# A change to a kernel

A Trainium2 kernel in Tile. Each change is traced through the code before it is run; then its result is given, and at the end why.

## The inputs

From the reference program:

~~~python
kernel_name = 'mk_conv_preact_d1_conv_nchw256_8b64b0'
def setup_inputs(seed: int = 0):
    np.random.seed(seed)
    _w = jnp.asarray
    def _rec_inputs():
        import jax
        import jax.numpy as jnp
        _gk = jax.random.key(seed)
        x = 7.22e-05 + 1 * jax.random.normal(jax.random.fold_in(_gk, 1), (32, 256, 32, 32), jnp.float32)
        return x
    x = _rec_inputs()
    def _L0_conv_setup():
        import jax, jax.numpy as jnp
        import numpy as np
        N_HEADS = 8
        EMBED_C = 256
        OUT_C = 256
        MASK_CENTER = True
        def _to_multihead(t):
            B, C, S = t.shape
            return jnp.transpose(t.reshape(B, N_HEADS, C // N_HEADS, S), (0, 1, 3, 2))
        key = jax.random.key(seed)
        ks = jax.random.split(key, 5)
        B, C, H, W = (32, 256, 32, 32)
        x = jax.random.normal(ks[0], (B, C, H, W), dtype=jnp.float32)
        s = 1.0 / np.sqrt(C)
        q_w = jax.random.normal(ks[1], (EMBED_C, C), dtype=jnp.float32) * s
        q_b = jax.random.normal(ks[2], (EMBED_C,), dtype=jnp.float32) * s
        kv_w = jax.random.normal(ks[3], (EMBED_C + OUT_C, C), dtype=jnp.float32) * s
        kv_b = jax.random.normal(ks[4], (EMBED_C + OUT_C,), dtype=jnp.float32) * s
        return {'x': x, 'q_w': q_w, 'q_b': q_b, 'kv_w': kv_w, 'kv_b': kv_b}
    _L0_conv_all = _L0_conv_setup()
    _L0_conv_in = {k: v for k, v in _L0_conv_all.items() if k in ('q_w', 'q_b', 'kv_w', 'kv_b', )}
    del _L0_conv_all
    return {
        "x": x,
        "L0_conv_q_w": _L0_conv_in["q_w"],
        "L0_conv_q_b": _L0_conv_in["q_b"],
        "L0_conv_kv_w": _L0_conv_in["kv_w"],
        "L0_conv_kv_b": _L0_conv_in["kv_b"],
    }
~~~

## The kernel

This version passes the check below.

~~~python
import math
from contextlib import ExitStack
import concourse.bass as bass
import concourse.tile as tile
from concourse import mybir
from concourse.masks import make_identity
from concourse._compat import with_exitstack
F32 = mybir.dt.float32
I32 = mybir.dt.int32
AF = mybir.ActivationFunctionType
ALU = mybir.AluOpType
AX = mybir.AxisListType
ENG = mybir.EngineType
PSUM = bass.MemoryType.PSUM
P = 128
HD = 32
CPG = 8
HALF = 512
MASKED = -10000.0
LOWEST = -1.0e30
SUM_MIN = 1.0e-20
SUM_MAX = 1.0e20
ROW = 64
LAG = 2
@with_exitstack
def tile_norm_attention_residual(
    ctx: ExitStack,
    tc: tile.TileContext,
    x: bass.AP,
    q_w: bass.AP,
    q_b: bass.AP,
    kv_w: bass.AP,
    kv_b: bass.AP,
    out: bass.AP,
):
    nc = tc.nc
    B, C, H, W = x.shape
    S = H * W
    NG = C // P
    NB = S // P
    NH = S // HALF
    BPH = HALF // P
    SCALE = 1.0 / math.sqrt(HD)
    const = ctx.enter_context(tc.tile_pool(name="const", bufs=1))
    x_in = x.rearrange("b (g p) h w -> b p g (h w)", p=P)
    x_out = out.rearrange("b (g p) h w -> b p g (h w)", p=P)
    ident = const.tile([P, P], F32, name="ident")
    make_identity(nc, ident)
    ones = const.tile([P, 1], F32, name="ones")
    nc.gpsimd.memset(ones, 1.0)
    power = const.tile([P, NG], F32, name="power")
    nc.gpsimd.memset(power, -0.5)
    pick = const.tile([P, HD], F32, name="pick")
    nc.gpsimd.memset(pick, 1.0)
    avg = const.tile([P, P // CPG, CPG], F32, name="avg")
    nc.gpsimd.memset(avg, 1.0 / CPG)
    nc.gpsimd.affine_select(
        out=avg, in_=avg, pattern=[[-CPG, P // CPG], [0, CPG]],
        compare_op=ALU.is_ge, fill=0.0, base=0, channel_multiplier=1,
    )
    nc.gpsimd.affine_select(
        out=avg, in_=avg, pattern=[[CPG, P // CPG], [0, CPG]],
        compare_op=ALU.is_ge, fill=0.0, base=CPG - 1, channel_multiplier=-1,
    )
    avg = avg.rearrange("p a b -> p (a b)")
    in_range = const.tile([P, ROW], F32, name="in_range")
    nc.gpsimd.memset(in_range, 1.0)
    eps = const.tile([P, 1], F32, name="eps")
    nc.gpsimd.memset(eps, 1e-5)
    wT = const.tile([P, NG, 3 * C], F32, name="wT")
    qk_bias = const.tile([P, 2, NG], F32, name="qk_bias")
    v_bias_col = const.tile([P, NG], F32, name="v_bias_col")
    v_bias = const.tile([P, C], F32, name="v_bias")
    def load_weights():
        with tc.tile_pool(name="wload", bufs=3) as wload, tc.tile_pool(name="ps_w", bufs=2, space=PSUM) as ps_w:
            wns = [wload.tile([P, NG, C], F32, tag="wn", name=f"wn_{n}") for n in range(3)]
            for wn, w in zip(wns, (q_w, kv_w[0:C], kv_w[C : 2 * C])):
                nc.scalar.dma_start(out=wn, in_=w.rearrange("(o p) c -> p o c", p=P))
            nc.scalar.dma_start(out=qk_bias[:, 0, :], in_=q_b.rearrange("(g p) -> p g", p=P))
            nc.scalar.dma_start(out=qk_bias[:, 1, :], in_=kv_b[0:C].rearrange("(g p) -> p g", p=P))
            nc.scalar.dma_start(out=v_bias_col, in_=kv_b[C : 2 * C].rearrange("(g p) -> p g", p=P))
            nc.scalar.dma_start(out=v_bias, in_=kv_b[C : 2 * C].rearrange("(o c) -> o c", o=1).broadcast_to([P, C]))
            nc.gpsimd.tensor_scalar_mul(qk_bias[:, 0, :], qk_bias[:, 0, :], SCALE)
            for n, wn in enumerate(wns):
                for cc in range(NG):
                    pt = ps_w.tile([P, C], F32, tag="pt", name=f"wt_{n}_{cc}")
                    for o in range(NG):
                        nc.tensor.transpose(pt[:, o * P : (o + 1) * P], wn[:, o, cc * P : (cc + 1) * P], ident)
                    nc.scalar.copy(wT[:, cc, n * C : (n + 1) * C], pt)
    def unshifted():
        live = {}
        xpool = tc.alloc_tile_pool(name="xpool", bufs=4)
        def load(b):
            live["x", b] = xpool.tile([P, NG, S], F32, tag="x", name=f"x_{b}")
            for g in range(NG):
                nc.sync.dma_start(out=live["x", b][:, g, :], in_=x_in[b, :, g, :])
        for b in range(min(2, B)):
            load(b)
        load_weights()
        work = tc.alloc_tile_pool(name="work", bufs=2)
        qkpool = tc.alloc_tile_pool(name="qkpool", bufs=4)
        epool = tc.alloc_tile_pool(name="epool", bufs=4)
        small = tc.alloc_tile_pool(name="small", bufs=2)
        dram = tc.alloc_tile_pool(name="dram", bufs=2, space=bass.MemoryType.DRAM)
        ps_s = tc.alloc_tile_pool(name="ps_s", bufs=3, space=PSUM)
        ps_o = tc.alloc_tile_pool(name="ps_o", bufs=1, space=PSUM)
        ps_m = tc.alloc_tile_pool(name="ps_m", bufs=1, space=PSUM)
        pools = [xpool, work, qkpool, epool, small, dram, ps_s, ps_o, ps_m]
        def misc(name):
            return ps_m.tile([P, HALF], F32, tag="misc", name=name)
        def product(out, lhsT, rhs, start=True, stop=True):
            for c in range(P // HD):
                part = slice(HD * c, HD * (c + 1))
                nc.tensor.matmul(
                    out[part], lhsT=lhsT[:, part], rhs=rhs, start=start, stop=stop, skip_group_check=True
                )
        def norm_channels(b, g):
            if g == 0:
                live["mv", b] = small.tile([P, NG, 2], F32, tag="mv", name=f"mv_{b}")
            st = small.tile([P, NH, 6], F32, tag="st", name=f"st_{b}_{g}")
            for c in range(NH):
                nc.vector.bn_stats(st[:, c, :], live["x", b][:, g, c * HALF : (c + 1) * HALF])
            nc.vector.bn_aggr(live["mv", b][:, g, :], st)
        def norm_mean(b):
            mv = live["mv", b]
            pm = misc(f"pm_{b}")
            product(pm[:, :NG], avg, mv[:, :, 0])
            mean = small.tile([P, NG], F32, tag="mean", name=f"mean_{b}")
            nc.scalar.copy(mean, pm[:, :NG])
            live["mean", b] = mean
        def norm_deviation(b):
            mv, mean = live["mv", b], live["mean", b]
            dev = small.tile([P, NG], F32, tag="dev", name=f"dev_{b}")
            nc.vector.tensor_sub(dev, mv[:, :, 0], mean)
            nc.vector.tensor_mul(dev, dev, dev)
            nc.vector.tensor_add(dev, dev, mv[:, :, 1])
            live["dev", b] = dev
        def norm_variance(b):
            pv = misc(f"pv_{b}")
            product(pv[:, :NG], avg, live.pop(("dev", b)))
            rstd = small.tile([P, NG], F32, tag="rstd", name=f"rstd_{b}")
            nc.scalar.activation(rstd, pv[:, :NG], AF.Identity, bias=eps)
            live["rstd", b] = rstd
        def norm_rstd(b):
            nc.gpsimd.tensor_tensor(live["rstd", b], live["rstd", b], power, ALU.pow)
        def norm_apply(b, cols):
            if cols.start == 0:
                live["xn", b] = work.tile([P, NG, S], F32, tag="xn", name=f"xn_{b}")
            mean, rstd = live["mean", b], live["rstd", b]
            for g in range(NG):
                nc.vector.tensor_scalar(
                    live["xn", b][:, g, cols], live["x", b][:, g, cols],
                    mean[:, g : g + 1], rstd[:, g : g + 1], ALU.subtract, ALU.mult,
                )
        def project_qk(b, g, n, hf):
            key = ("qk"[n], b, g)
            if hf == 0:
                live[key] = qkpool.tile([P, S], F32, tag="qk"[n], name=f"{'qk'[n]}_{b}_{g}")
            cols = slice(hf * HALF, (hf + 1) * HALF)
            pp = misc(f"pp_{b}_{g}_{n}_{hf}")
            for cc in range(NG):
                product(
                    pp, wT[:, cc, n * C + g * P : n * C + (g + 1) * P], live["xn", b][:, cc, cols],
                    start=cc == 0, stop=cc == NG - 1,
                )
            nc.scalar.activation(
                live[key][:, cols], pp, AF.Identity, bias=qk_bias[:, n, g : g + 1], scale=(SCALE, 1.0)[n],
            )
        def project_v(b, n):
            if n == 0:
                live["v", b] = work.tile([P, NB, C], F32, tag="v", name=f"v_{b}")
            pp = misc(f"ppv_{b}_{n}").rearrange("p (s c) -> p s c", c=C)
            for s in range(2):
                for cc in range(NG):
                    product(
                        pp[:, s, :], live["xn", b][:, cc, (2 * n + s) * P : (2 * n + s + 1) * P],
                        wT[:, cc, 2 * C : 3 * C], start=cc == 0, stop=cc == NG - 1,
                    )
            nc.scalar.copy(live["v", b][:, 2 * n : 2 * n + 2, :], pp)
        def projections(b):
            qk = [[lambda g=g, hf=hf, n=n: project_qk(b, g, n, hf) for n in range(2)] for g in range(NG) for hf in range(NH)]
            v = [lambda n=n: project_v(b, n) for n in range(NB // 2)]
            return qk[0] + v[:1] + qk[1] + v[1:3] + qk[2] + v[3:] + qk[3]
        def blocks(hf, k):
            d = k - hf * BPH
            own = slice(max(d, 0) * P, HALF)
            if d == 1:
                return [(k, own, own), (k + 2, slice(0, P), slice(HALF - P, HALF))]
            return [(k, own, own)]
        def scores(b, g, hf, k):
            q, kk = live["q", b, g], live["k", b, g]
            d = k - hf * BPH
            tag = "e0" if k == 0 else "e"
            e = epool.tile([P, 4, HALF], F32, tag=tag, bufs=3 if k == 0 else None, name=f"{tag}_{b}_{g}_{hf}_{k}")
            pairs = [ps_s.tile([P, 2, HALF], F32, tag="sT", name=f"sT_{b}_{g}_{hf}_{k}_{a}") for a in range(2)]
            for kb, cols, of in blocks(hf, k):
                for j in range(4):
                    rows = slice(HD * j, HD * (j + 1))
                    nc.tensor.matmul(
                        pairs[j // 2][:, j % 2, cols], lhsT=kk[rows, kb * P : (kb + 1) * P],
                        rhs=q[rows, hf * HALF + of.start : hf * HALF + of.stop],
                        start=True, stop=True, skip_group_check=True,
                    )
            c0 = 2 * P if d == 2 else 0
            for a in range(2):
                nc.scalar.activation(e[:, 2 * a : 2 * a + 2, c0:], pairs[a][:, :, c0:], AF.Exp)
            if d >= 0:
                n = 2 if d == 1 else 1
                diagonal = e[:, :, c0 : c0 + n * P].rearrange("p j (n q) -> p j n q", q=P)
                nc.gpsimd.affine_select(
                    out=diagonal, in_=diagonal, pattern=[[0, 4], [0, n], [1, P]],
                    compare_op=ALU.is_gt, fill=0.0, base=0, channel_multiplier=-1,
                )
                if k == 0:
                    nc.gpsimd.memset(e[0:1, :, 0:1], 1.0)
            live["e", b, g, hf, k] = e
        def values(b, g, hf, k):
            last = k == hf * BPH + 2
            e = live.pop(("e", b, g, hf, k))
            if k == 0:
                live["acc"] = ps_o.tile([P, HALF], F32, tag="acc", name=f"acc_{b}_{g}_{hf}")
                live["sum", b, g, hf] = e
            acc, total = live["acc"], live["sum", b, g, hf]
            for kb, cols, of in blocks(hf, k):
                for j in range(4):
                    h = 4 * g + j
                    nc.tensor.matmul(
                        acc[HD * j : HD * (j + 1), of], lhsT=live["v", b][:, kb, h * HD : (h + 1) * HD],
                        rhs=e[:, j, cols], start=k == 0, stop=last, skip_group_check=True,
                    )
                if k:
                    nc.vector.tensor_add(total[:, :, of], total[:, :, of], e[:, :, cols])
            if last:
                if (g, hf) == (0, 0):
                    live["num", b] = work.tile([P, NG, S], F32, tag="num", name=f"num_{b}")
                nc.scalar.copy(live["num", b][:, g, hf * HALF : (hf + 1) * HALF], acc)
        def sums(b, g, hf):
            n = NH * g + hf
            total = live.pop(("sum", b, g, hf))
            pd = misc(f"pd_{b}_{n}")
            for j in range(4):
                nc.tensor.matmul(
                    pd[HD * j : HD * (j + 1), :], lhsT=pick, rhs=total[:, j, :],
                    start=True, stop=True, skip_group_check=True,
                )
            den = small.tile([P, HALF], F32, tag="den", name=f"den_{b}_{n}")
            nc.scalar.copy(den, pd)
            live["pd", b] = pd
            if n == 0:
                live["sums", b] = dram.tile([4, 4, HALF], F32, tag="sums", name=f"sums_{b}")
            nc.sync.dma_start(out=live["sums", b][n], in_=den[::HD, :])
        def spread_rows(t):
            return t.rearrange("n j (r c) -> (n j r) c", c=ROW)
        def gather(b, ns):
            if ns.start == 0:
                live["rows", b] = small.tile([P, ROW], F32, tag="rows", name=f"rows_{b}")
            part = slice(ns.start * HD, ns.stop * HD)
            nc.sync.dma_start(out=live["rows", b][part], in_=spread_rows(live["sums", b])[part])
        def check_sums(b, ns):
            part = slice(ns.start * HD, ns.stop * HD)
            rows, ok = live["rows", b][part], in_range[part]
            nc.vector.scalar_tensor_tensor(ok, rows, SUM_MIN, ok, ALU.is_ge, ALU.mult)
            nc.vector.scalar_tensor_tensor(ok, rows, SUM_MAX, ok, ALU.is_le, ALU.mult)
        def invert(b, ns):
            part = slice(ns.start * HD, ns.stop * HD)
            inv = small.tile([P, ROW], F32, tag="inv", name=f"inv_{b}")
            nc.vector.reciprocal(inv[part], live["rows", b][part])
            live["inv", b] = dram.tile([4, 4, HALF], F32, tag="inv", name=f"inverses_{b}")
            nc.sync.dma_start(out=spread_rows(live["inv", b])[part], in_=inv[part])
            live["rb", b] = work.tile([P, NG, S], F32, tag="rb", name=f"rb_{b}")
            for n in ns:
                g, hf = divmod(n, NH)
                nc.sync.dma_start(
                    out=live["rb", b][:, g, hf * HALF : (hf + 1) * HALF],
                    in_=live["inv", b][n].unsqueeze(1).broadcast_to([4, HD, HALF]),
                )
        def finish(b, n, within=slice(0, HALF)):
            g, hf = divmod(n, NH)
            cols = slice(hf * HALF + within.start, hf * HALF + within.stop)
            num, rb, xt = live["num", b], live["rb", b], live["x", b]
            nc.vector.tensor_mul(rb[:, g, cols], num[:, g, cols], rb[:, g, cols])
            nc.vector.scalar_tensor_tensor(
                rb[:, g, cols], rb[:, g, cols], v_bias_col[:, g : g + 1], xt[:, g, cols], ALU.add, ALU.add
            )
            if cols.start == 0:
                nc.vector.tensor_copy(rb[:, g, 0:1], xt[:, g, 0:1])
            nc.sync.dma_start(out=x_out[b, :, g, cols], in_=rb[:, g, cols])
        def finish_last(b):
            g, hf = NG - 1, NH - 1
            for c in range(2):
                within = slice(c * HALF // 2, (c + 1) * HALF // 2)
                nc.vector.reciprocal(
                    live["rb", b][:, g, hf * HALF + within.start : hf * HALF + within.stop], live["pd", b][:, within]
                )
                finish(b, 3, within)
        per = [(g, hf, k) for g in range(NG) for hf in range(NH) for k in range(hf * BPH + 3)]
        steps = [(b, *s) for b in range(B) for s in per]
        N = len(per)
        at, after = {}, {}
        def when(i, f, where=at):
            where.setdefault(i, []).append(f)
        def prepare(b, whens):
            both = [slice(hf * HALF, (hf + 1) * HALF) for hf in range(NH)]
            for n, f in zip(whens, (
                lambda: norm_channels(b, 0), lambda: norm_channels(b, 1), lambda: norm_mean(b),
                lambda: norm_deviation(b), lambda: norm_variance(b), lambda: norm_rstd(b),
                lambda: norm_apply(b, both[0]), lambda: norm_apply(b, both[1]),
            )):
                if n is None:
                    f()
                else:
                    when(n, f)
        PROJECT = (-6, -5, -3, -2, -1, 1, 4, 5, 7, 8, 9, 11)
        PREPARE = (-36, -35, -30, -28, -20, -19, -18, -18)
        SUMS = LAG + 2
        FINISH = (N + 11, N + 12, N + 14, N + 15)
        every = range(4)
        with tc.manual_schedule(engines={ENG.PE, ENG.Activation, ENG.DVE, ENG.Pool}):
            prepare(0, [None] * 8)
            for n, f in zip((None, None, 0, 0, 1, 1) + PROJECT[6:], projections(0)):
                if n is None:
                    f()
                else:
                    when(n, f)
            if B > 1:
                prepare(1, (None, None, 2, 4, 6, 7, 8, 9))
            for b in range(B):
                first, last = b * N, b == B - 1
                if b >= 1:
                    for n, f in zip(PROJECT, projections(b)):
                        when(first + n, f)
                if b >= 2:
                    when(max(first - 2 * N - 2, 0), lambda b=b: load(b))
                    prepare(b, [first + n for n in PREPARE])
                for s, (g, hf, k) in enumerate(per):
                    if k == hf * BPH + 2:
                        n = first + s + (LAG if last and s == N - 1 else SUMS)
                        when(n, lambda b=b, g=g, hf=hf: sums(b, g, hf), after)
                if not last:
                    when(first + N + 4, lambda b=b: gather(b, every))
                    when(first + N + 6, lambda b=b: check_sums(b, every))
                    when(first + N + 6, lambda b=b: invert(b, every))
                    for n in every:
                        when(first + FINISH[n], lambda b=b, n=n: finish(b, n))
                else:
                    when(first + N - 4, lambda b=b: gather(b, every[:3]), after)
                    when(first + N - 2, lambda b=b: check_sums(b, every[:3]))
                    when(first + N - 2, lambda b=b: invert(b, every[:3]))
                    for n in every[:3]:
                        when(first + N + n - 1, lambda b=b, n=n: finish(b, n))
                    when(first + N + LAG, lambda b=b: gather(b, every[3:]))
                    when(first + N + LAG, lambda b=b: finish_last(b))
                    when(first + N + LAG, lambda b=b: check_sums(b, every[3:]))
            for i in range(max(max(at), max(after), len(steps) + LAG) + 1):
                if i < len(steps):
                    scores(*steps[i])
                for f in at.get(i, ()):
                    f()
                if LAG <= i < len(steps) + LAG:
                    values(*steps[i - LAG])
                for f in after.get(i, ()):
                    f()
            worst = const.tile([P, 1], F32, name="worst")
            nc.vector.tensor_reduce(worst, in_range, AX.X, ALU.min)
            pc = misc("pc")
            nc.tensor.matmul(pc[0:1, 0:1], lhsT=worst, rhs=ones, start=True, stop=True)
            outside = const.tile([1, 1], I32, name="outside")
            nc.vector.tensor_scalar(outside, pc[0:1, 0:1], -1.0, float(P), ALU.mult, ALU.add)
        for p in reversed(pools):
            p.release()
        return outside
    def shifted():
        with ExitStack() as inner:
            pool = inner.enter_context(tc.tile_pool(name="g_pool", bufs=1))
            rows = inner.enter_context(tc.tile_pool(name="g_rows", bufs=2))
            ps_a = inner.enter_context(tc.tile_pool(name="g_ps_a", bufs=2, space=PSUM))
            ps_b = inner.enter_context(tc.tile_pool(name="g_ps_b", bufs=2, space=PSUM))
            ps_c = inner.enter_context(tc.tile_pool(name="g_ps_c", bufs=2, space=PSUM))
            masked_bias = pool.tile([P, 1], F32, name="masked_bias")
            nc.gpsimd.memset(masked_bias, MASKED)
            hidden_i = pool.tile([P, NB], I32, name="hidden_i")
            nc.gpsimd.iota(hidden_i, pattern=[[-P, NB]], base=S, channel_multiplier=-1)
            hidden = pool.tile([P, NB], F32, name="hidden")
            nc.vector.tensor_copy(hidden, hidden_i)
            mask = pool.tile([P, P], F32, name="mask")
            nc.gpsimd.memset(mask, 0.0)
            nc.gpsimd.affine_select(
                out=mask, in_=mask, pattern=[[-1, P]],
                compare_op=ALU.is_gt, fill=LOWEST, base=0, channel_multiplier=1,
            )
            with tc.For_i(0, B, 1) as b:
                xt = pool.tile([P, NG, S], F32, name="g_x")
                nc.sync.dma_start(out=xt, in_=x_in[bass.ds(b, 1)].rearrange("o p g s -> p (o g) s"))
                mv = rows.tile([P, NG, 2], F32, name="g_mv")
                for g in range(NG):
                    st = rows.tile([P, NH, 6], F32, name="g_st")
                    for c in range(NH):
                        nc.vector.bn_stats(st[:, c, :], xt[:, g, c * HALF : (c + 1) * HALF])
                    nc.vector.bn_aggr(mv[:, g, :], st)
                pm = ps_c.tile([P, HALF], F32, tag="c", name="g_pm")
                nc.tensor.matmul(pm[:, :NG], lhsT=avg, rhs=mv[:, :, 0], start=True, stop=True)
                mean = rows.tile([P, NG], F32, name="g_mean")
                nc.vector.tensor_copy(mean, pm[:, :NG])
                dev = rows.tile([P, NG], F32, name="g_dev")
                nc.vector.tensor_sub(dev, mv[:, :, 0], mean)
                nc.vector.tensor_mul(dev, dev, dev)
                nc.vector.tensor_add(dev, dev, mv[:, :, 1])
                pv = ps_c.tile([P, HALF], F32, tag="c", name="g_pv")
                nc.tensor.matmul(pv[:, :NG], lhsT=avg, rhs=dev, start=True, stop=True)
                rstd = rows.tile([P, NG], F32, name="g_rstd")
                nc.vector.tensor_scalar_add(rstd, pv[:, :NG], 1e-5)
                nc.gpsimd.tensor_tensor(rstd, rstd, power, ALU.pow)
                xn = pool.tile([P, NG, S], F32, name="g_xn")
                for g in range(NG):
                    nc.vector.tensor_scalar(
                        xn[:, g, :], xt[:, g, :], mean[:, g : g + 1], rstd[:, g : g + 1], ALU.subtract, ALU.mult
                    )
                v = pool.tile([P, NB, C], F32, name="g_v")
                for k in range(NB):
                    pp = ps_c.tile([P, HALF], F32, tag="c", name="g_ppv")
                    for cc in range(NG):
                        nc.tensor.matmul(
                            pp[:, :C], lhsT=xn[:, cc, k * P : (k + 1) * P], rhs=wT[:, cc, 2 * C : 3 * C],
                            start=cc == 0, stop=cc == NG - 1,
                        )
                    nc.vector.tensor_add(v[:, k, :], pp[:, :C], v_bias)
                y = pool.tile([P, NG, S], F32, name="g_y")
                for g in range(NG):
                    qk = []
                    for n in range(2):
                        t = pool.tile([P, S], F32, name=f"g_{'qk'[n]}")
                        for hf in range(NH):
                            pp = ps_c.tile([P, HALF], F32, tag="c", name="g_pp")
                            for cc in range(NG):
                                nc.tensor.matmul(
                                    pp, lhsT=wT[:, cc, n * C + g * P : n * C + (g + 1) * P],
                                    rhs=xn[:, cc, hf * HALF : (hf + 1) * HALF], start=cc == 0, stop=cc == NG - 1,
                                )
                            nc.scalar.activation(
                                t[:, hf * HALF : (hf + 1) * HALF], pp, AF.Identity,
                                bias=qk_bias[:, n, g : g + 1], scale=(SCALE, 1.0)[n],
                            )
                        qk.append(t)
                    q, kk = qk
                    for i in range(NB):
                        n_k = (i + 1) * P
                        acc = ps_c.tile([P, HALF], F32, tag="c", name="g_acc")
                        for j in range(4):
                            part = slice(HD * j, HD * (j + 1))
                            h = 4 * g + j
                            sc = ps_a.tile([P, S], F32, tag="sc", name="g_sc")
                            for k0 in range(0, n_k, HALF):
                                k1 = min(k0 + HALF, n_k)
                                nc.tensor.matmul(
                                    sc[:, k0:k1], lhsT=q[part, i * P : (i + 1) * P], rhs=kk[part, k0:k1],
                                    start=True, stop=True,
                                )
                            diagonal = sc[:, i * P : n_k]
                            nc.vector.tensor_add(diagonal, diagonal, mask)
                            shift = rows.tile([P, 1], F32, name="g_shift")
                            nc.vector.tensor_reduce(shift, sc[:, :n_k], AX.X, ALU.max)
                            nc.vector.tensor_scalar(shift, shift, -1.0, -MASKED, ALU.mult, ALU.min)
                            rest = rows.tile([P, 1], F32, name="g_rest")
                            nc.scalar.activation(rest, shift, AF.Exp, bias=masked_bias)
                            nc.vector.tensor_mul(rest, rest, hidden[:, i : i + 1])
                            e = rows.tile([P, S], F32, name="g_e")
                            total = rows.tile([P, 1], F32, name="g_total")
                            nc.scalar.activation(e[:, :n_k], sc[:, :n_k], AF.Exp, bias=shift, accum_out=total)
                            nc.vector.tensor_add(total, total, rest)
                            nc.vector.reciprocal(total, total)
                            nc.vector.tensor_scalar(e[:, :n_k], e[:, :n_k], total, None, ALU.mult)
                            eT = rows.tile([P, NB, P], F32, name="g_eT")
                            for k in range(i + 1):
                                pt = ps_b.tile([P, P], F32, tag="pt", name="g_pt")
                                nc.tensor.transpose(pt, e[:, k * P : (k + 1) * P], ident)
                                nc.vector.tensor_copy(eT[:, k, :], pt)
                            for k in range(i + 1):
                                nc.tensor.matmul(
                                    acc[part, :P], lhsT=v[:, k, h * HD : (h + 1) * HD], rhs=eT[:, k, :],
                                    start=k == 0, stop=k == i, skip_group_check=True,
                                )
                        cols = slice(i * P, n_k)
                        nc.vector.tensor_add(y[:, g, cols], xt[:, g, cols], acc[:, :P])
                nc.sync.dma_start(out=x_out[bass.ds(b, 1)].rearrange("o p g s -> p (o g) s"), in_=y)
    outside = unshifted()
    again = nc.values_load(outside[0:1, 0:1], min_val=0, max_val=P)
    with tc.If(again > 0):
        shifted()
_INS = ["x", "L0_conv_q_w", "L0_conv_q_b", "L0_conv_kv_w", "L0_conv_kv_b"]
def kernel(**inputs):
    import numpy as _np
    import concourse.bacc as _bacc
    import concourse.tile as _tile
    from concourse import mybir as _mybir
    from concourse.bass_utils import run_bass_kernel_spmd as _run
    nc = _bacc.Bacc("TRN2", target_bir_lowering=False, num_devices=1)
    arrays, args = {}, []
    for name in _INS:
        a = _np.ascontiguousarray(inputs[name])
        arrays[f"in_{name}_dram"] = a
        args.append(nc.dram_tensor(f"in_{name}_dram", a.shape, _mybir.dt.from_np(a.dtype), kind="ExternalInput").ap())
    shape = inputs["x"].shape
    args.append(nc.dram_tensor("out_0_dram", shape, _mybir.dt.float32, kind="ExternalOutput").ap())
    with _tile.TileContext(nc) as tc:
        tile_norm_attention_residual(tc, *args)
    r = _run(nc, [arrays], core_ids=[0])
    return r.results[0]["out_0_dram"]
~~~

## The check

Each version is built for the chip and then run in the instruction-level simulator with its race detector on. The run must end, and the outputs must be finite and agree with the reference within bounds. A version can fail by a data race, a semaphore race, a deadlock, NaN or inf, wrong values, a read of memory that it has not written, or a refusal by the build. The simulator fills memory that was never written with NaN and refuses most reads of bytes that still belong to an earlier tile. Tile gives a tile its slot at its first write; tiles of one tag take their slots in the order in which the code first writes them, while other ready work may be reordered; a deadlock over slots is found when the kernel is built.

## Change 1, to the kernel above

~~~diff
--- before.py
+++ after.py
@@ -20,8 +20,8 @@
 LOWEST = -1.0e30
 SUM_MIN = 1.0e-20
 SUM_MAX = 1.0e20
+HALFBANK = HALF // 2
 ROW = 64
-LAG = 2
 @with_exitstack
 def tile_norm_attention_residual(
     ctx: ExitStack,
@@ -98,8 +98,8 @@
             load(b)
         load_weights()
         work = tc.alloc_tile_pool(name="work", bufs=2)
-        qkpool = tc.alloc_tile_pool(name="qkpool", bufs=4)
-        epool = tc.alloc_tile_pool(name="epool", bufs=4)
+        qkpool = tc.alloc_tile_pool(name="qkpool", bufs=3)
+        epool = tc.alloc_tile_pool(name="epool", bufs=3)
         small = tc.alloc_tile_pool(name="small", bufs=2)
         dram = tc.alloc_tile_pool(name="dram", bufs=2, space=bass.MemoryType.DRAM)
         ps_s = tc.alloc_tile_pool(name="ps_s", bufs=3, space=PSUM)
@@ -181,54 +181,74 @@
             qk = [[lambda g=g, hf=hf, n=n: project_qk(b, g, n, hf) for n in range(2)] for g in range(NG) for hf in range(NH)]
             v = [lambda n=n: project_v(b, n) for n in range(NB // 2)]
             return qk[0] + v[:1] + qk[1] + v[1:3] + qk[2] + v[3:] + qk[3]
-        def blocks(hf, k):
+        def piece(g, hf, k, part=None):
             d = k - hf * BPH
-            own = slice(max(d, 0) * P, HALF)
             if d == 1:
-                return [(k, own, own), (k + 2, slice(0, P), slice(HALF - P, HALF))]
-            return [(k, own, own)]
-        def scores(b, g, hf, k):
-            q, kk = live["q", b, g], live["k", b, g]
-            d = k - hf * BPH
-            tag = "e0" if k == 0 else "e"
-            e = epool.tile([P, 4, HALF], F32, tag=tag, bufs=3 if k == 0 else None, name=f"{tag}_{b}_{g}_{hf}_{k}")
-            pairs = [ps_s.tile([P, 2, HALF], F32, tag="sT", name=f"sT_{b}_{g}_{hf}_{k}_{a}") for a in range(2)]
-            for kb, cols, of in blocks(hf, k):
-                for j in range(4):
-                    rows = slice(HD * j, HD * (j + 1))
-                    nc.tensor.matmul(
-                        pairs[j // 2][:, j % 2, cols], lhsT=kk[rows, kb * P : (kb + 1) * P],
-                        rhs=q[rows, hf * HALF + of.start : hf * HALF + of.stop],
-                        start=True, stop=True, skip_group_check=True,
-                    )
-            c0 = 2 * P if d == 2 else 0
+                blocks = [(k, slice(P, HALF), slice(P, HALF)), (k + 2, slice(0, P), slice(3 * P, HALF))]
+            elif d == 2:
+                blocks = [(k, slice(0, HALFBANK), slice(HALFBANK, HALF))]
+            elif part is not None:
+                blocks = [(k, slice(0, HALFBANK), slice(part * HALFBANK, (part + 1) * HALFBANK))]
+            else:
+                blocks = [(k, slice(0, HALF), slice(0, HALF))]
+            return g, hf, k, part, tuple(blocks)
+        def scores_of(pc, pair, j, name):
+            b, (g, hf, k, part, blocks) = pc
+            rows = slice(HD * j, HD * (j + 1))
+            for kb, cols, of in blocks:
+                ins = nc.tensor.matmul(
+                    pair[:, cols], lhsT=live["k", b, g][rows, kb * P : (kb + 1) * P],
+                    rhs=live["q", b, g][rows, hf * HALF + of.start : hf * HALF + of.stop],
+                    start=True, stop=True, skip_group_check=True,
+                )
+            return ins
+        def mask(pc, e):
+            g, hf, k, part, blocks = pc
+            if k < hf * BPH:
+                return
+            n = len(blocks)
+            diagonal = e[:, :, : n * P].rearrange("p j (n q) -> p j n q", q=P)
+            nc.gpsimd.affine_select(
+                out=diagonal, in_=diagonal, pattern=[[0, 4], [0, n], [1, P]],
+                compare_op=ALU.is_gt, fill=0.0, base=0, channel_multiplier=-1,
+            )
+            if k == 0:
+                nc.gpsimd.memset(e[0:1, :, 0:1], 1.0)
+        def scores(b, full, half):
+            tag = "e0" if full[2] == 0 else "e"
+            name = f"{b}_{full[0]}_{full[1]}_{full[2]}"
+            e = epool.tile([P, 4, HALF], F32, tag=tag, name=f"{tag}_{name}")
+            eh = epool.tile([P, 4, HALFBANK], F32, tag="eh", bufs=4, name=f"eh_{name}")
+            pairs = [ps_s.tile([P, 2, HALF], F32, tag="sT", name=f"sT_{name}_{a}") for a in range(3)]
+            short = pairs[2].rearrange("p bank (n q) -> p bank n q", n=2)
+            for j in (2, 3):
+                scores_of((b, half), short[:, j % 2, 1, :], j, name)
+            for j in range(4):
+                scores_of((b, full), pairs[j // 2][:, j % 2, :], j, name)
+            for j in range(2):
+                scores_of((b, half), short[:, j, 0, :], j, name)
             for a in range(2):
-                nc.scalar.activation(e[:, 2 * a : 2 * a + 2, c0:], pairs[a][:, :, c0:], AF.Exp)
-            if d >= 0:
-                n = 2 if d == 1 else 1
-                diagonal = e[:, :, c0 : c0 + n * P].rearrange("p j (n q) -> p j n q", q=P)
-                nc.gpsimd.affine_select(
-                    out=diagonal, in_=diagonal, pattern=[[0, 4], [0, n], [1, P]],
-                    compare_op=ALU.is_gt, fill=0.0, base=0, channel_multiplier=-1,
-                )
-                if k == 0:
-                    nc.gpsimd.memset(e[0:1, :, 0:1], 1.0)
-            live["e", b, g, hf, k] = e
-        def values(b, g, hf, k):
-            last = k == hf * BPH + 2
-            e = live.pop(("e", b, g, hf, k))
-            if k == 0:
+                nc.scalar.activation(e[:, 2 * a : 2 * a + 2, :], pairs[a], AF.Exp)
+            nc.scalar.activation(eh.rearrange("p (n bank) q -> p bank n q", n=2), short, AF.Exp)
+            mask(full, e)
+            mask(half, eh)
+            live["e", b, full], live["e", b, half] = e, eh
+        def values(b, pc):
+            g, hf, k, part, blocks = pc
+            first, last = k == 0, k == hf * BPH + (1 if hf == 0 else 2)
+            e = live.pop(("e", b, pc))
+            if first:
                 live["acc"] = ps_o.tile([P, HALF], F32, tag="acc", name=f"acc_{b}_{g}_{hf}")
                 live["sum", b, g, hf] = e
             acc, total = live["acc"], live["sum", b, g, hf]
-            for kb, cols, of in blocks(hf, k):
+            for kb, cols, of in blocks:
                 for j in range(4):
                     h = 4 * g + j
                     nc.tensor.matmul(
                         acc[HD * j : HD * (j + 1), of], lhsT=live["v", b][:, kb, h * HD : (h + 1) * HD],
-                        rhs=e[:, j, cols], start=k == 0, stop=last, skip_group_check=True,
+                        rhs=e[:, j, cols], start=first, stop=last, skip_group_check=True,
                     )
-                if k:
+                if not first:
                     nc.vector.tensor_add(total[:, :, of], total[:, :, of], e[:, :, cols])
             if last:
                 if (g, hf) == (0, 0):
@@ -293,9 +313,19 @@
                     live["rb", b][:, g, hf * HALF + within.start : hf * HALF + within.stop], live["pd", b][:, within]
                 )
                 finish(b, 3, within)
-        per = [(g, hf, k) for g in range(NG) for hf in range(NH) for k in range(hf * BPH + 3)]
-        steps = [(b, *s) for b in range(B) for s in per]
-        N = len(per)
+        visits, products = [], []
+        for g in range(NG):
+            f = [[piece(g, 0, k) for k in range(3)], [piece(g, 1, k) for k in range(7)]]
+            h = {(k, n): piece(g, 1, k, n) for k in (1, 2) for n in range(2)}
+            visits += [
+                (f[0][0], f[0][2]), (f[0][1], h[1, 0]), (f[1][0], h[1, 1]),
+                (f[1][3], h[2, 0]), (f[1][4], h[2, 1]), (f[1][5], f[1][6]),
+            ]
+            products += [
+                (f[0][0], f[0][2]), (f[0][1],), (f[1][0], h[1, 0], h[1, 1]),
+                (f[1][3], h[2, 0]), (f[1][4], h[2, 1]), (f[1][5], f[1][6]),
+            ]
+        N = len(visits)
         at, after = {}, {}
         def when(i, f, where=at):
             where.setdefault(i, []).append(f)
@@ -309,57 +339,59 @@
                 if n is None:
                     f()
                 else:
-                    when(n, f)
-        PROJECT = (-6, -5, -3, -2, -1, 1, 4, 5, 7, 8, 9, 11)
-        PREPARE = (-36, -35, -30, -28, -20, -19, -18, -18)
-        SUMS = LAG + 2
-        FINISH = (N + 11, N + 12, N + 14, N + 15)
+                    when(n, f, after)
+        PROJECT = (-4, -3, -2, -1, 0, 1, 2, 3, 4, 5, 6, 7)
+        PREPARE = (-22, -21, -20, -19, -18, -16, -11, -11)
+        SUMS = (3, 7, 9, 13)
+        FINISH = (N + 7, N + 7, N + 8, N + 9)
         every = range(4)
         with tc.manual_schedule(engines={ENG.PE, ENG.Activation, ENG.DVE, ENG.Pool}):
             prepare(0, [None] * 8)
-            for n, f in zip((None, None, 0, 0, 1, 1) + PROJECT[6:], projections(0)):
+            units = projections(0)
+            for n, f in zip((None, None, 0, 0, 0, 1) + PROJECT[6:], units[:2] + units[4:5] + units[2:4] + units[5:]):
                 if n is None:
                     f()
                 else:
                     when(n, f)
             if B > 1:
-                prepare(1, (None, None, 2, 4, 6, 7, 8, 9))
+                prepare(1, (None, None, 0, 1, 2, 3, 3, 3))
             for b in range(B):
                 first, last = b * N, b == B - 1
                 if b >= 1:
                     for n, f in zip(PROJECT, projections(b)):
                         when(first + n, f)
                 if b >= 2:
-                    when(max(first - 2 * N - 2, 0), lambda b=b: load(b))
+                    when(max(first - 2 * N - 1, 0), lambda b=b: load(b))
                     prepare(b, [first + n for n in PREPARE])
-                for s, (g, hf, k) in enumerate(per):
-                    if k == hf * BPH + 2:
-                        n = first + s + (LAG if last and s == N - 1 else SUMS)
-                        when(n, lambda b=b, g=g, hf=hf: sums(b, g, hf), after)
+                for n in every:
+                    v = first + (N if last and n == 3 else SUMS[n])
+                    when(v, lambda b=b, n=n: sums(b, *divmod(n, NH)), after)
                 if not last:
-                    when(first + N + 4, lambda b=b: gather(b, every))
-                    when(first + N + 6, lambda b=b: check_sums(b, every))
-                    when(first + N + 6, lambda b=b: invert(b, every))
+                    when(first + N + 2, lambda b=b: gather(b, every))
+                    when(first + N + 4, lambda b=b: check_sums(b, every))
+                    when(first + N + 4, lambda b=b: invert(b, every))
                     for n in every:
-                        when(first + FINISH[n], lambda b=b, n=n: finish(b, n))
+                        when(first + FINISH[n], lambda b=b, n=n: finish(b, n), after)
                 else:
-                    when(first + N - 4, lambda b=b: gather(b, every[:3]), after)
-                    when(first + N - 2, lambda b=b: check_sums(b, every[:3]))
-                    when(first + N - 2, lambda b=b: invert(b, every[:3]))
+                    when(first + N - 2, lambda b=b: gather(b, every[:3]))
+                    when(first + N - 1, lambda b=b: check_sums(b, every[:3]))
+                    when(first + N - 1, lambda b=b: invert(b, every[:3]))
                     for n in every[:3]:
-                        when(first + N + n - 1, lambda b=b, n=n: finish(b, n))
-                    when(first + N + LAG, lambda b=b: gather(b, every[3:]))
-                    when(first + N + LAG, lambda b=b: finish_last(b))
-                    when(first + N + LAG, lambda b=b: check_sums(b, every[3:]))
-            for i in range(max(max(at), max(after), len(steps) + LAG) + 1):
-                if i < len(steps):
-                    scores(*steps[i])
-                for f in at.get(i, ()):
+                        when(first + N, lambda b=b, n=n: finish(b, n), after)
+                    when(first + N, lambda b=b: gather(b, every[3:]), after)
+                    when(first + N, lambda b=b: finish_last(b), after)
+                    when(first + N, lambda b=b: check_sums(b, every[3:]), after)
+            for i in range(B * N + 1):
+                if i < B * N:
+                    scores(i // N, *visits[i % N])
+                for f in at.pop(i, ()):
                     f()
-                if LAG <= i < len(steps) + LAG:
-                    values(*steps[i - LAG])
-                for f in after.get(i, ()):
+                if i:
+                    for pc in products[(i - 1) % N]:
+                        values((i - 1) // N, pc)
+                for f in after.pop(i, ()):
                     f()
+            assert not at and not after
             worst = const.tile([P, 1], F32, name="worst")
             nc.vector.tensor_reduce(worst, in_range, AX.X, ALU.min)
             pc = misc("pc")
~~~

### Trace

1. Hunks in order.
- Constants: `HALFBANK` = 256 added, `LAG` removed.
- `qkpool` and `epool` go from 4 to 3 bufs (tags q, k, e, e0).
- `piece`, `scores_of`, `mask`, new `scores`: three `sT` tiles per visit in `ps_s` (bufs 3, 2 banks each), new tag `eh` [P,4,256] with 4 bufs; `values` takes a piece.
- `visits` and `products`: N = 12 per batch.
- `prepare` units go to `after`; PROJECT, PREPARE, SUMS, FINISH renumbered; new main loop with values one step behind.

2. SBUF per partition, in KiB: xpool 32; work xn 16, v 16, num 16, rb 16; q, k 24 (was 32); e 24 (was 32), e0 24, eh 16. The total is unchanged at 184. PSUM stays at 6+1+1 banks.

3. Pieces. f[0][0]: block 0, cols 0:512. f[0][1]: blocks 1 (128:512) and 3 (cols 0:128, of 384:512). f[0][2]: block 2, cols 0:256, of 256:512. For hf 1: f[1][0], f[1][3], f[1][4] full; f[1][5] blocks 5 and 7; f[1][6] block 6; h[1,*], h[2,*] cover blocks 1 and 2 in two halves. Key blocks 0..3 for hf 0 and 0..7 for hf 1 are each covered once. Every `pairs` bank and both halves of each `short` bank are written before Exp reads them.

4. `eh` layout. Head j=2,3 goes to `short[:, j%2, 1]`, j=0,1 to `short[:, j, 0]`. The output view `p (n bank) q -> p bank n q` maps to head n*2+bank: (bank 1, n 1) = 3, (bank 1, n 0) = 1. The mapping is right.

5. Masks. `mask(half)` for f[0][2]: n=1, cols 0:128 are queries 256:384 against keys 256:384, the diagonal. h pieces have k=1,2 < 4 and return. f[1][4] masks cols 0:128 (queries 512:640, block 4). f[0][1] masks cols 0:128 (block 3 diagonal) and 128:256 (block 1 diagonal). The `memset` fires only for f[0][0], since f[1][0] has k=0 < 4.

6. Row tiles in a bank. Bank 0 of `short` now takes j=2 (rows 64:96) in cols 256:512 and j=0 (rows 0:32) in cols 0:256; bank 1 takes j=3 and j=1. Before the change each bank had one j. The Trainium skill, PSUM — Partial Sum Buffer, states that two TensorE writes from different row tiles of one tiling mode into one bank and quadrant collide and that software must synchronise them. Each output has M=128, so all four quadrants are shared. Do the intervening matmuls separate them? Issue order in visit 0: short j2, short j3, full j0, j1, j2, j3, short j0, short j1. The Trainium skill, TensorE: Matmul & The Clock Gate, states that matmuls start and end in program order, but that matmuls in different row groups run concurrently, starting a few ns apart. Short j0 follows full j0 on its own row group, and full j2 follows short j2 on its row group, so overlap in time on silicon is unlikely. That is a timing argument, not a wait.

7. Is there a formal order? Tile gives two TensorE instructions queue order only, insufficient across row tiles, and the remedy it expects is a PSUM tile per row tile. Here one tile, `pairs[2]`, holds both. `scores_of` returns `ins`, but all three call loops discard it; no dependency or drain is added. Could an incidental wait close it? A wait between the two would have to follow from completion of short j2. The waits that fall between are slot releases: `pairs[0]` and `pairs[1]` wait for the previous visit's Exp reads, which precede short j2 and say nothing of its completion. In visit 0 the three slots are free, so no wait sits there at all. The two writes to bank 0 of `short` from row tiles 2 and 0 stay unordered, at the first visit.

8. `sT` slots. First writes: pairs[2], pairs[0], pairs[1]. The next visit's pairs[2] takes a slot freed by ACT Exps issued in the visit before. PE waits on ACT work that needs only earlier PE work, so there is no cycle.

9. Batch 0 projections. units = q00, k00, v0, q01, k01, v1, v2, q10, k10, v3, q11, k11. Reordered: q00, k00 now; k01, v0, q01 at 0; v1 at 1; v2 2; q10 3; k10 4; v3 5; q11 6; k11 7. Visit 1 needs q01 (h[1,0]), written at 0. values at i=1 needs v blocks 0 and 2: v0 and v1 run in `at` before values. i=2 needs blocks 1, 3. i=5 needs block 4 (v2 at 2). i=6 needs 5, 7, 6 (v3 at 5). Visit 6 needs q10, k10; visit 7 needs q11 (at 6); k11 is first read at visit 10. For b≥1: q01 at −1, k01 at 0, v1 at 1, the rest the same. All precede their reads.

10. `eh` lifetime. h[1,0] is written at visit 1 and read at i=3 with h[1,1]; at most three are live of four. `e0`: (0,0) lives 0→3, (0,1) 2→7, (1,0) 6→9, (1,1) 8→13, next batch 12; three slots suffice.

11. `acc` and `last`. hf 0: f[0][0] start, f[0][2], then f[0][1] last (k=1). hf 1: f[1][0] first, f[1][6] last (k=6). The copies land at i = 2, 6, 8, 12, and `sums` at 3, 7, 9, 13 follows each. For the last batch `sums` n=3 is at `after[first+12]`, registered before `finish`, `gather` and `finish_last`.

12. Other rings. q/k with 3 bufs: q(b+1,0) at first+8, while q(b,0) is freed at 5; fits. `load(b)` at first−25 reuses x(b−4), last read by finish at first−48+21 = first−27. `xn(b)` at first−11 reuses xn(b−2), last read at first−17. `num(b)` at first+2 reuses num(b−2), freed at first−3. `rb` is freed at +21 and reused at +40. Batch 30's finish at 360+21 = 381 ≤ 384, so the assert holds. `prepare(1)` ends at 3, before projections at 8. `prepare(2)` runs from 2, after `load(2)` at 0; mean(2) at 4 follows norm_apply(1) at 3.

13. Weighing. Values, slots, space and schedule indices all close. The one open fault is step 7: two row tiles write one bank of `short` with only queue order between them, in every visit from the first. The doubt is whether the detector credits the four intervening matmuls, which include both row groups, as ordering. The forecast is a PSUM bank race, with a pass as the alternative.

Verdict before the run: it fails with a data race (chance of passing: 42 in 100).

### Result

The version failed with a data race.

~~~text
PsumBankConflict: PSUM bank conflict (core 0): PE WRITE(sT_0_0_0_0_2_226) and the earlier PE WRITE(sT_0_0_0_0_2_226) both use PSUM bank 0, partitions 0-31, and nothing orders them: the earlier instruction is PE instruction #37 and engine PE is only synchronized with PE instructions through #36. PSUM collision: two Tensor Engine matmuls from different row tiles (stationary operands at SBUF partitions 64 and 0, tiling mode 32x128) write the same PSUM bank quadrant (partitions 0-127 and 0-127) without ordering. The PE array runs different row tiles of one tiling mode concurrently; on trn2 this is NRT error 1004 (PSUM_COLLISION) at 4 or more fp32 columns per matmul and silently wrong sums at 1-2 columns.
Prior Instruction I-227 :  PE Matmult wait:S[Activation_49]>=10 out=[dt.float32@sT_0_0_0_0_2_226_set+256:[[1024, 128], [1, 256]]] in=[dt.float32@q_0_0_191_set+65792:[[1024, 32], [1, 256]], dt.float32@k_0_0_202_set+65792:[[1024, 32], [1, 128]]] start_tensor_calc=True stop_tensor_calc=True tile_size=(32, 128) tile_position=(64, 0) 
Current Instruction I-233 :  PE Matmult out=[dt.float32@sT_0_0_0_0_2_226_set:[[1024, 128], [1, 256]]] in=[dt.float32@q_0_0_191_set+256:[[1024, 32], [1, 256]], dt.float32@k_0_0_202_set+256:[[1024, 32], [1, 128]]] start_tensor_calc=True stop_tensor_calc=True tile_size=(32, 128) tile_position=(0, 0) 
~~~

## Trying a fix

Step 7 found this: I-227 is short j=2 (row tile 64), I-233 short j=0 (row tile 0), bank 0, visit 0. PE is synchronized only through #36, before #37. Bank 1 repeats it with j=3, j=1; reading heads 2 and 3 early mends both.

~~~diff
--- before.py
+++ after.py
@@ -226,9 +226,10 @@
             for j in range(4):
                 scores_of((b, full), pairs[j // 2][:, j % 2, :], j, name)
+            nc.scalar.activation(eh[:, 2:4, :], short[:, :, 1, :], AF.Exp)
             for j in range(2):
                 scores_of((b, half), short[:, j, 0, :], j, name)
             for a in range(2):
                 nc.scalar.activation(e[:, 2 * a : 2 * a + 2, :], pairs[a], AF.Exp)
-            nc.scalar.activation(eh.rearrange("p (n bank) q -> p bank n q", n=2), short, AF.Exp)
+            nc.scalar.activation(eh[:, 0:2, :], short[:, :, 0, :], AF.Exp)
             mask(full, e)
             mask(half, eh)
~~~

The early Exp waits for short j=2 and j=3. Tile serializes two engines on one bank of a tensor, so short j=0 and j=1 wait for that Exp and thereby for both matmuls. The packing, the three `sT` tiles and all space totals stay. Every new wait points to earlier code, so no cycle forms. The risk is that dependencies follow bytes instead of banks, or a later hidden fault; both look small. Chance of passing: 88 in 100.

The patched version passed the check.

The run confirms that a wait on the early Exp orders both bank pairs; whether the split Exp gives the same result on a chip was not run. The patch cures the fault but adds more order than needed: short j=0 and j=1 wait for an Activation read besides the two matmuls. It gives up the single Exp over `eh`. No other printed place shows the slip.

## Why change 1 failed

The rule is from the Trainium skill, PSUM — Partial Sum Buffer: writes from different row tiles of one tiling mode into one bank and quadrant need synchronisation by software. Before the change, `pairs[j // 2][:, j % 2, cols]` gave each bank one row tile.

On a chip an overlap raises error 1004 at 256 columns. Whether the intervening matmul on rows 64:96 already prevents the overlap is not run.

The trace in hindsight. The forecast was right. Steps 6 and 7 decided it. Step 13 is false in the count of "the four intervening matmuls": in visit 0, five stand between short j2 and short j0, namely short j3 and full j0 to j3; four are only the full ones. Where the full piece has two blocks, nine stand between. The first result settles the doubt of step 13: the detector does not count those matmuls as ordering. Step 6's remark that overlap on silicon is unlikely remains a guess, not run. Three details are also false, without bearing on the verdict. Step 1 lists e0 among the tags that go from 4 to 3 bufs, but e0 already had 3 through `bufs=3 if k == 0 else None`. Step 9's "the rest the same" for b≥1 does not hold for q00, k00 and v0, which `PROJECT` puts at −4, −3 and −2. Step 8's "needs only earlier PE work" leaves out that an Exp into a reused `e` or `eh` slot also waits for the Vector additions that read the earlier tile; these come earlier in the code too, so there is still no cycle. The trace named no second fault, and the patched version showed none in its run.

To carry over. When a change packs the outputs of matmuls of one tiling mode whose operands start at different 32-partition offsets into one bank and quadrant of PSUM, check that a wait that covers the earlier matmul's completion, directly or through another engine, or an explicit drain stands before the later one. Disjoint columns and matmuls issued in between did not count as ordering here.
